# A change to a kernel

A Trainium2 kernel in raw Bass. Each change is traced through the code before it is run; then its result is given, and at the end why.

## The inputs

From the reference program:

~~~python
kernel_name = 'mk_conv_preact_d2_conv_nchw256_r2_41809a'
~~~

The reference program's inputs, by name, type and shape:

~~~text
x: float32 [16, 128, 32, 32]
L0_conv_g1: float32 [128]
L0_conv_w_qkv: float32 [384, 128]
L0_conv_mem_kv: float32 [2, 4, 32, 4]
L0_conv_w_out: float32 [128, 128]
L0_conv_b_out: float32 [128]
L0_conv_g2: float32 [128]
L1_conv_expert_weight: float32 [3, 128, 128, 3, 3]
L1_conv_rconv_w: float32 [16, 128]
L1_conv_rconv_b: float32 [16]
L1_conv_fc_w: float32 [384, 256]
L1_conv_fc_b: float32 [384]
~~~

## The kernel

This version passes the check below. Parts that the changes do not touch are left out, as marked.

~~~python
from contextlib import ExitStack
import concourse.bass as bass
from concourse import mybir
F32 = mybir.dt.float32
F32R = mybir.dt.float32r
ALU = mybir.AluOpType
ACT = mybir.ActivationFunctionType
AX = mybir.AxisListType
def attention_condconv_kernel(
    nc: bass.Bass,
    x: bass.AP,
    g1: bass.AP,
    w_qkv: bass.AP,
    mem_kv: bass.AP,
    w_out: bass.AP,
    b_out: bass.AP,
    g2: bass.AP,
    expert_weight: bass.AP,
    rconv_w: bass.AP,
    rconv_b: bass.AP,
    fc_w: bass.AP,
    fc_b: bass.AP,
    out: bass.AP,
):
    B, C, H, W = x.shape
    N = H * W
    NT = N // 128
    _, HEADS, DH, MEM = mem_kv.shape
    HID = HEADS * DH
    K, CO, _, KH, KW = expert_weight.shape
    TAPS = KH * KW
    RC = rconv_w.shape[0]
    SP = 4
    CELL = (H // SP) * (W // SP)
    RF = RC * SP * SP
    GC = C // 32
    HH = H // 2
    QKV = 3 * HID
    QK = 2 * HID
    CEXT = C + 2
    GN_EPS, NORM_MIN = 1e-5, 1e-12
    assert C == 128 and HID == 128 and CO == 128 and HH * W == 512 and RF <= 512 and B % 2 == 0
    x_d = x.rearrange("b c h w -> b c (h w)")
    out_d = out.rearrange("b c h w -> b c (h w)")
    ctx = ExitStack()
    with ctx:
        def sb(name, shape, dt=F32):
            return ctx.enter_context(nc.sbuf_tensor(name, shape, dt))
        def psum(name, shape):
            return ctx.enter_context(nc.psum_tensor(name, shape, F32))
        def sem(name):
            return ctx.enter_context(nc.semaphore(name))
# ... lines 53 to 73 left out
        expert_raw = sb("expert_raw", [128, K, C * TAPS])
        experts = sb("experts", [128, K, TAPS * CO])
        rconv_raw = sb("rconv_raw", [RC, C])
        rconv_t = sb("rconv_t", [128, RC])
# ... lines 78 to 132 left out
        gate_n = sb("gate_n", [128, K])
        w_second = sb("w_second", [128, TAPS * CO])
        w_full = sb("w_full", [128, TAPS * CO])
        w_hi = [sb(f"w_hi{p}", [128, TAPS, CO], F32R) for p in range(2)]
        w_lo = [sb(f"w_lo{p}", [128, TAPS, CO], F32R) for p in range(2)]
        img_hi = [sb(f"img_hi{p}", [128, H, W], F32R) for p in range(2)]
        img_lo = [sb(f"img_lo{p}", [128, H, W], F32R) for p in range(2)]
# ... lines 140 to 144 left out
        result = [spare[:, N * p:N * p + N] for p in range(2)]
        w_first = spare[:, 2 * N:2 * N + TAPS * CO]
        ps_conv = [psum(f"ps_conv{h}", [128, 512]) for h in range(2)]
        ps_qkv = [psum(f"ps_qkv{h}", [128, 512]) for h in range(2)]
        ps_y = psum("ps_y", [128, 1024])
# ... lines 150 to 158 left out
        setup_act = sem("setup_act")
        expert_tiles = sem("expert_tiles")
        experts_ready = [sem(f"experts_ready{n}") for n in range(2)]
        xa_loaded = [sem(f"xa_loaded{p}") for p in range(2)]
        xb_loaded = [sem(f"xb_loaded{p}") for p in range(2)]
# ... lines 164 to 249 left out
        def tile(t):
            return slice(128 * t, 128 * t + 128)
        def half(h):
            return slice(512 * h, 512 * h + 512)
        def image(flat):
            return flat.rearrange("p (h w) -> p h w", w=W)
        def within(b):
            return not isinstance(b, int) or b < B
        def past(b, n):
            return not isinstance(b, int) or b >= n
        def slot_count(b, p):
            return 8 * (b - p) + 16
        OLDEST = 4
        STEPS = B + 5
        FIRST, LAST = 9, B - 1
        def run_steps(eng, step):
            for t in range(-1, FIRST):
                step(t, t % 2)
            with eng.Fori(FIRST, LAST - 1, 2) as i:
                step(i, FIRST % 2)
                step(i + 1, 1 - FIRST % 2)
            for t in range(LAST, STEPS):
                step(t, t % 2)
        GAP = 3
        def columns(j):
            if not isinstance(j, int):
                return slice(0, 2)
            return slice(0 if j < B else 1, 2 if j >= GAP else 1)
        def turn(part, t, p, age):
            j = t - age
            if not isinstance(j, int) or 0 <= j < B + GAP:
                part(j, (p - age) % 2)
        def do(part, t, p, age, *args):
            b = t - age
            if not isinstance(b, int) or 0 <= b < B:
                part(b, (p - age) % 2, *args)
        def once(part, t, at, *args):
            if isinstance(t, int) and t == at:
                part(*args)
        block = ctx.enter_context(nc.Block())
        @block.sync
        def _(sp):
            def load_xa(b, p):
                if past(b, 2):
                    sp.wait_ge(x1_done, b - 1)
                    sp.wait_ge(x1_hi_done, b - 1)
                sp.dma_start(xa[p][:, :], x_d[b]).then_inc(xa_loaded[p], 16)
            def load_xb(b, p):
                if past(b, 2):
                    sp.wait_ge(x2_done, b - 1)
                sp.dma_start(xb[p][:, :], x_d[b]).then_inc(xb_loaded[p], 16)
            def store(b, p):
                sp.wait_ge(result_done, 2 * (b + 1))
                sp.dma_start(out_d[b], result[p]).then_inc(stored[p], 16)
            def flat(img):
                return img[:, :, :].bitcast(F32).rearrange("p h w -> p (h w)")
            def shift_images(b, p):
                sp.wait_ge(img_hi_done, b + 1)
                sp.dma_start(flat(left_hi[p])[:, 1:N], flat(img_hi[p])[:, 0:N - 1]).then_inc(shifted[p], 16)
                sp.dma_start(flat(right_hi[p])[:, 0:N - 1], flat(img_hi[p])[:, 1:N]).then_inc(shifted[p], 16)
                sp.wait_ge(img_lo_done, b + 1)
                sp.dma_start(flat(left_lo[p])[:, 1:N], flat(img_lo[p])[:, 0:N - 1]).then_inc(shifted[p], 16)
                sp.dma_start(flat(right_lo[p])[:, 0:N - 1], flat(img_lo[p])[:, 1:N]).then_inc(shifted[p], 16)
            def load_constants():
                sp.dma_start(wqkv_raw[:, :, :], w_qkv.rearrange("(s o) c -> o s c", s=3)).then_inc(consts_loaded, 16)
                sp.dma_start(g1_c[:, :], g1.rearrange("(c a) -> c a", a=1)).then_inc(consts_loaded, 16)
                sp.dma_start(mem_c[:, :, :], mem_kv.rearrange("s h d m -> (h d) s m")).then_inc(consts_loaded, 16)
                sp.dma_start(wout_raw[:, :], w_out).then_inc(consts_loaded, 16)
                sp.dma_start(bias_raw[:, :], b_out.rearrange("(a c) -> a c", a=1).to_broadcast((128, C))).then_inc(consts_loaded, 16)
                sp.dma_start(rconv_raw[:, :], rconv_w).then_inc(consts_loaded, 16)
            def load_late_constants():
                sp.dma_start(g2_c[:, :], g2.rearrange("(c a) -> c a", a=1)).then_inc(late_consts_loaded, 16)
                sp.dma_start(rconv_bias[:, :], rconv_b.rearrange("(a r) -> a r", a=1).to_broadcast((128, RC))).then_inc(late_consts_loaded, 16)
                sp.dma_start(fc[:, :, 0:RF], fc_w.rearrange("(k c) j -> c k j", k=K)).then_inc(late_consts_loaded, 16)
                sp.dma_start(fc[:, :, RF:RF + 1], fc_b.rearrange("(k c a) -> c k a", k=K, a=1), allow_slow_non_contiguous=True).then_inc(late_consts_loaded, 16)
                sp.dma_start(expert_raw[:, :, :], expert_weight.rearrange("k o c i j -> o k (c i j)")).then_inc(experts_loaded, 16)
            def step(t, p):
                once(load_late_constants, t, 1)
                once(load_constants, t, 0)
                do(load_xa, t, p, -1)
                do(load_xb, t, p, 2)
                do(shift_images, t, p, 3)
                do(store, t, p, 4)
            run_steps(sp, step)
            for p in range(2):
                sp.wait_ge(stored[p], 16 * (B // 2))
        CONSTS, LATE_CONSTS = 16 * 6, 16 * 4
        EXPERT_GROUPS = [(k, first, min(4, TAPS - first)) for k in range(K) for first in range(0, TAPS, 4)]
        EXPERT_FILLS = len(EXPERT_GROUPS)
# ... lines 339 to 376 left out
            def gn1_shift(b, p):
                pool.wait_ge(rstd_done, b + 1)
                nc.gpsimd.tensor_tensor(shift1[p][:, :], nmean[p][:, 0:1], rstd[p][:, 0:1], ALU.mult).then_inc(shift1_done, 1)
            def normalise1(b, p):
                pool.wait_ge(xa_loaded[p], slot_count(b, p))
                if past(b, 1):
                    pool.wait_ge(x1_lo_done, b)
                    pool.wait_ge(x_t_ps, 2 * b)
                pool.wait_ge(shift1_done, b + 1).then_inc(x1_started, 1)
                nc.gpsimd.tensor_scalar(x1[:, :], xa[p][:, :], rstd[p][:, 0:1], shift1[p][:, :], ALU.mult, ALU.add).then_inc(x1_done, 1)
            def low1(b, p):
                pool.wait_ge(x1_done, b + 1)
                pool.wait_ge(x1_hi_done, b + 1)
                if past(b, 1):
                    pool.wait_ge(qkv_ps, NT * b)
                nc.gpsimd.tensor_tensor(x1_lo[:, :], x1[:, :], x1_hi[:, :].bitcast(F32), ALU.subtract).then_inc(x1_lo_done, 1)
            def rms1(b, p):
                pool.wait_ge(ssq1_done, b + 1)
                if past(b, 1):
                    pool.wait_ge(qkv_done, NT * b)
                    pool.wait_ge(x_scaled_done, b)
                nc.gpsimd.tensor_tensor(scale1[:, :], ssq1[:, :], minus_half[:, :], ALU.pow).then_inc(scale1_done, 1)
            def x_scale(b, p):
                pool.wait_ge(x_nt_done, 2 * (b + 1))
                pool.wait_ge(scale1_done, b + 1)
                nc.gpsimd.tensor_tensor(x_nt[p][:, :, 0:C], x_nt[p][:, :, 0:C],
                                        scale1[:, :].unsqueeze(2).to_broadcast((128, NT, C)),
                                        ALU.mult).then_inc(x_scaled_done, 1)
            def q_normalise(b, p):
                pool.wait_ge(q_rsum_done, b + 1)
                nc.gpsimd.tensor_tensor(q_exp[:, :, :], q_exp[:, :, :],
                                        q_rsum[:, :].unsqueeze(2).to_broadcast((128, NT * HEADS, DH)),
                                        ALU.mult).then_inc(q_norm_done, 1)
            def rms2(b, p):
                pool.wait_ge(ssq2_done, b + 1)
                if past(b, 1):
                    pool.wait_ge(y_scaled_done, 2 * b)
                nc.gpsimd.tensor_tensor(scale2[:, :], ssq2[:, :], minus_half[:, :], ALU.pow).then_inc(scale2_done, 1)
# ... lines 415 to 424 left out
            def filters_low(b, p):
                pool.wait_ge(w_full_done, b + 1)
                pool.wait_ge(w_hi_done, b + 1)
                if past(b, 2):
                    pool.wait_ge(conv_ps, 2 * (b - 1))
                nc.gpsimd.tensor_tensor(w_lo[p][:, :, :].rearrange("p t o -> p (t o)"), w_full[:, :],
                                        w_hi[p][:, :, :].bitcast(F32).rearrange("p t o -> p (t o)"),
                                        ALU.subtract).then_inc(w_lo_done, 1)
            def image_edges(b, p):
                pool.wait_ge(shifted[p], 32 * (b - p) + 64)
                for img, column in ((left_hi, 0), (left_lo, 0), (right_hi, W - 1), (right_lo, W - 1)):
                    last = nc.gpsimd.tensor_tensor(img[p][:, :, column:column + 1], zeros[:, :].unsqueeze(2), zeros[:, :].unsqueeze(2), ALU.add)
                last.then_inc(edges_done, 1)
# ... lines 438 to 451 left out
        def _(act):
            act.wait_ge(setup_dve, 1)
            nc.scalar.activation(wqk_hi[:, :], wqkv_t[:, 0:QK], ACT.Copy).then_inc(setup_act, 1)
            def squares1(b, p, h):
                act.wait_ge(x_t_ps, 2 * b + h + 1)
                if past(b, 1):
                    act.wait_ge(ssq1_done, b)
                    act.wait_ge(ssq1_sum_done, 2 * b)
                for t in range(NT // 2 * h, NT // 2 * (h + 1)):
                    last = nc.scalar.activation(squares[:, tile(t)], ps_qkv[h][:, tile(t % (NT // 2))], ACT.Square,
                                                accum_out=ssq1_sum[:, t:t + 1])
                last.then_inc(ssq1_sum_done, 1)
            def x_copy(b, p, h):
                if past(b, 2):
                    act.wait_ge(k_x_ps, b - 1)
                act.wait_ge(ssq1_sum_done, 2 * b + h + 1)
                nc.scalar.activation(x_nt[p][:, NT // 2 * h:NT // 2 * (h + 1), 0:C],
                                     ps_qkv[h][:, :].rearrange("p (t c) -> p t c", c=C), ACT.Copy).then_inc(x_nt_done, 1)
            def high1(b, p):
                act.wait_ge(shift1_done, b + 1)
                act.wait_ge(xa_loaded[p], slot_count(b, p))
                if past(b, 1):
                    act.wait_ge(qkv_ps, NT * b)
                    act.wait_ge(x1_lo_done, b)
                nc.scalar.activation(x1_hi[:, :], xa[p][:, :], ACT.Identity, bias=shift1[p][:, :], scale=rstd[p][:, 0:1]).then_inc(x1_hi_done, 1)
            def qkv_evacuate(b, p, t):
                if t == 0:
                    act.wait_ge(scale1_done, b + 1)
                    if past(b, 1):
                        act.wait_ge(k_sub_done, b)
                        act.wait_ge(q_sub_done, b)
                act.wait_ge(qkv_ps, NT * b + t + 1)
                nc.scalar.activation(qk[:, t, :], ps_qkv[t % 2][:, 0:QK], ACT.Copy, scale=scale1[:, t:t + 1]).then_inc(qkv_done, 1)
            def memk_exponent(b, p):
                act.wait_ge(memk_sub_done, b + 1)
                nc.scalar.activation(memk_exp[0:MEM, :], memk_exp[0:MEM, :], ACT.Exp).then_inc(memk_exp_done, 1)
            def k_exponent(b, p):
                act.wait_ge(k_sub_done, b + 1)
                nc.scalar.activation(k_exp[:, :, :], k_exp[:, :, :], ACT.Exp).then_inc(k_exp_done, 1)
            def q_exponent(b, p):
                act.wait_ge(q_sub_done, b + 1)
                nc.scalar.activation(q_exp[:, :, :], q_exp[:, :, :], ACT.Exp).then_inc(q_exp_done, 1)
            def k_x_evacuate(b, p):
                act.wait_ge(k_x_ps, b + 1)
                if past(b, 1):
                    act.wait_ge(x_k_ps, b)
                    act.wait_ge(k_rsum_done, b)
                nc.scalar.activation(k_x[:, :], ps_att[:, 0:CEXT], ACT.Copy).then_inc(k_x_done, 1)
            def x_k_evacuate(b, p):
                act.wait_ge(x_k_ps, b + 1)
                if past(b, 1):
                    act.wait_ge(context_ps, b)
                nc.scalar.activation(x_k[:, :], ps_att[:, 0:HID], ACT.Copy).then_inc(x_k_done, 1)
            def q_evacuate(b, p, h):
                if past(b, 2):
                    act.wait_ge(y_ps, b - 1)
                act.wait_ge(q_t_ps, 2 * b + h + 1)
                nc.scalar.activation(q_t[p][:, half(h)], ps_y[:, half(h)], ACT.Copy).then_inc(q_t_done, 1)
            def squares2(b, p):
                act.wait_ge(y_ps, b + 1)
                if past(b, 1):
                    act.wait_ge(ssq2_done, b)
                    act.wait_ge(ssq2_sum_done, b)
                    act.wait_ge(y_t_ps, 2 * b)
                for t in range(NT):
                    last = nc.scalar.activation(y_scaled[:, t, :], ps_y[:, tile(t)], ACT.Square, accum_out=ssq2_sum[:, t:t + 1])
                last.then_inc(ssq2_sum_done, 1)
            def y_scale(b, p, h):
                act.wait_ge(scale2_done, b + 1)
                act.wait_ge(ssq2_sum_done, b + 1)
                for t in range(NT // 2 * h, NT // 2 * (h + 1)):
                    last = nc.scalar.activation(y_scaled[:, t, :], ps_y[:, tile(t)], ACT.Copy, scale=scale2[:, t:t + 1])
                last.then_inc(y_scaled_done, 1)
            def image_high(b, p):
                act.wait_ge(nmean_done, b + GAP + 1)
                if past(b, 2):
                    act.wait_ge(conv_ps, 2 * (b - 1))
                nc.scalar.activation(img_hi[p][:, :, :], image(x2[p][:, :]), ACT.Identity, bias=nmean[(p + GAP) % 2][:, 1:2]).then_inc(img_hi_done, 1)
            def gate_exponent(b, p):
                act.wait_ge(route_zr_done, b + 1)
                nc.scalar.activation(route_e[:, :], route_zr[:, :], ACT.Exp, scale=-1.0).then_inc(route_e_done, 1)
            def filters_first(b, p):
                if not past(b, 1):
                    act.wait_ge(experts_ready[0], (EXPERT_FILLS + 1) // 2)
                    act.wait_ge(experts_ready[1], EXPERT_FILLS // 2)
                act.wait_ge(gate_n_done, b + 1)
                if past(b, 1):
                    act.wait_ge(w_second_done, b)
                nc.scalar.activation(w_first, experts[:, 0, :], ACT.Copy, scale=gate_n[:, 0:1]).then_inc(w_first_done, 1)
            def filters_high(b, p):
                act.wait_ge(w_full_done, b + 1)
                if past(b, 2):
                    act.wait_ge(conv_ps, 2 * (b - 1))
                nc.scalar.activation(w_hi[p][:, :, :].rearrange("p t o -> p (t o)"), w_full[:, :], ACT.Copy).then_inc(w_hi_done, 1)
            def results(b, p, h):
                if not past(b, 1):
                    act.wait_ge(expert_tiles, EXPERT_FILLS)
                act.wait_ge(gmean2_done, b + 1)
                act.wait_ge(conv_ps, 2 * b + h + 1)
                if past(b, 2):
                    act.wait_ge(stored[p], slot_count(b - 2, p))
                nc.scalar.activation(result[p][:, half(h)], ps_conv[h][:, :], ACT.Identity, bias=gmean2[p][:, :]).then_inc(result_done, 1)
            def expert_evacuate(n):
                k, first, taps = EXPERT_GROUPS[n]
                act.wait_ge(expert_tiles, n + 1)
                nc.scalar.activation(experts[:, k, first * CO:(first + taps) * CO], ps_conv[n % 2][:, 0:taps * CO], ACT.Copy).then_inc(experts_ready[n % 2], 1)
            def step(t, p):
                do(gate_exponent, t, p, 4)
                do(qkv_evacuate, t, p, 2, 4)
                do(qkv_evacuate, t, p, 2, 5)
                do(filters_first, t, p, 4)
                do(qkv_evacuate, t, p, 2, 6)
                do(qkv_evacuate, t, p, 2, 7)
                do(results, t, p, 5, 0)
                once(expert_evacuate, t, 3, 6)
                once(expert_evacuate, t, 2, 4)
                do(filters_high, t, p, 4)
                do(q_exponent, t, p, 2)
                do(y_scale, t, p, 3, 0)
                do(y_scale, t, p, 3, 1)
                do(high1, t, p, 1)
                do(squares1, t, p, 1, 0)
                do(memk_exponent, t, p, 2)
                do(k_exponent, t, p, 2)
                do(squares1, t, p, 1, 1)
                do(x_copy, t, p, 1, 0)
                do(results, t, p, 5, 1)
                do(k_x_evacuate, t, p, 2)
                do(x_copy, t, p, 1, 1)
                do(x_k_evacuate, t, p, 2)
                do(q_evacuate, t, p, 2, 0)
                once(expert_evacuate, t, 1, 0)
                do(qkv_evacuate, t, p, 1, 0)
                once(expert_evacuate, t, 3, 8)
                do(qkv_evacuate, t, p, 1, 1)
                do(q_evacuate, t, p, 2, 1)
                do(image_high, t, p, 3)
                do(qkv_evacuate, t, p, 1, 2)
                do(qkv_evacuate, t, p, 1, 3)
                do(squares2, t, p, 2)
                once(expert_evacuate, t, 1, 2)
            run_steps(act, step)
        @block.vector
        def _(dve):
            v = nc.vector
            def constants():
                dve.wait_ge(consts_loaded, CONSTS)
                dve.wait_ge(setup_pe, 1)
                v.tensor_scalar(wqkv_t[:, :], ps_y[:, 0:QKV], g1_c[:, :], None, ALU.mult)
                v.tensor_copy(rconv_t[:, :], ps_y[:, 512:512 + RC]).then_inc(setup_dve, 1)
                dve.wait_ge(setup_act, 1)
                v.tensor_tensor(wqk_lo[:, :], wqkv_t[:, 0:QK], wqk_hi[:, :].bitcast(F32), ALU.subtract).then_inc(setup_dve, 1)
                dve.wait_ge(setup_pe, 2)
                v.tensor_copy(wout_t[:, :], ps_att[:, 0:C])
                v.tensor_copy(memk_t[:, :], ps_att[0:MEM, 128:256])
                v.tensor_copy(memv_t[0:MEM, :], ps_att[0:MEM, 256:384])
                v.tensor_scalar(bias_share[:, :], bias_raw[:, :], 1.0 / HEADS, None, ALU.mult)
                v.tensor_reduce(memk_max[:, :], mem_c[:, 0, :], AX.X, ALU.max).then_inc(setup_dve, 1)
                dve.wait_ge(setup_dve, 3)
            def gn1_stats(b, p):
                dve.wait_ge(xa_loaded[p], slot_count(b, p))
                if past(b, 1):
                    dve.wait_ge(meanvar1_done, b)
                for h in range(2):
                    last = v.bn_stats(stats1[:, h, :], xa[p][:, half(h)])
                last.then_inc(stats1_done, 1)
            def gn1_aggregate(b, p):
                if past(b, 1):
                    dve.wait_ge(gmean_ps, b)
                    dve.wait_ge(spread_done, b)
                dve.wait_ge(stats1_done, b + 1).then_inc(stats1_read, 1)
                v.bn_aggr(meanvar[:, 0, :], stats1[:, :, :].rearrange("p h s -> p (h s)")).then_inc(meanvar1_done, 1)
            def means(j, p):
                dve.wait_ge(gmean_ps, j + 1)
                if past(j, 2) and within(j - 2):
                    dve.wait_ge(shift1_done, j - 1)
                if past(j, 2 + GAP):
                    dve.wait_ge(img_hi_done, j - 1 - GAP)
                    dve.wait_ge(img_lo_done, j - 1 - GAP)
                c = columns(j)
                v.tensor_scalar(nmean[p][:, c], ps_stat[:, c], -1.0, None, ALU.mult).then_inc(nmean_done, 1)
            def differences(j, p):
                dve.wait_ge(nmean_done, j + 1)
                c = columns(j)
                v.tensor_tensor(dev[:, c], meanvar[:, c, 0], nmean[p][:, c], ALU.add).then_inc(dev_done, 1)
            def spreads(j, p):
                dve.wait_ge(dev_done, j + 1)
                if past(j, 1):
                    dve.wait_ge(gvar_ps, j)
                c = columns(j)
                for i in range(c.start, c.stop):
                    last = v.scalar_tensor_tensor(spread[:, i:i + 1], dev[:, i:i + 1], dev[:, i:i + 1], meanvar[:, i, 1:2], ALU.mult, ALU.add)
                last.then_inc(spread_done, 1)
            def variances(j, p):
                dve.wait_ge(gvar_ps, j + 1)
                if past(j, 1):
                    dve.wait_ge(rstd_done, j)
                c = columns(j)
                v.tensor_scalar(gvar[:, c], ps_stat[:, c], GN_EPS, None, ALU.add).then_inc(gvar_done, 1)
            def rms1(b, p):
                dve.wait_ge(ssq1_sum_done, 2 * (b + 1))
                if past(b, 1):
                    dve.wait_ge(scale1_done, b)
                v.tensor_scalar(ssq1[:, :], ssq1_sum[:, :], 1.0 / C, NORM_MIN ** 2 / C, ALU.mult, ALU.max).then_inc(ssq1_done, 1)
            def k_halves(b, p):
                dve.wait_ge(qkv_done, NT * (b + 1))
                if past(b, 1):
                    dve.wait_ge(k_quarter_done, b)
                k = qk[:, :, HID:2 * HID]
                v.tensor_tensor(k_half[:, :, :], k[:, 0:NT // 2, :], k[:, NT // 2:NT, :], ALU.max).then_inc(k_half_done, 1)
            def k_quarters(b, p):
                dve.wait_ge(k_half_done, b + 1)
                if past(b, 1):
                    dve.wait_ge(k_part_done, b)
                v.tensor_tensor(k_quarter[:, :, :], k_half[:, 0:NT // 4, :], k_half[:, NT // 4:NT // 2, :], ALU.max).then_inc(k_quarter_done, 1)
            def k_partial_max(b, p):
                dve.wait_ge(k_quarter_done, b + 1)
                if past(b, 1):
                    dve.wait_ge(k_part_ps, b)
                v.tensor_tensor(k_max_part[:, :], k_quarter[:, 0, :], k_quarter[:, 1, :], ALU.max).then_inc(k_part_done, 1)
            def k_maximum(b, p):
                dve.wait_ge(k_part_ps, b + 1)
                if past(b, 1):
                    dve.wait_ge(k_max_all_done, b)
                v.tensor_reduce(k_max[:, :], ps_att[:, 0:128], AX.X, ALU.max).then_inc(k_max_done, 1)
            def k_maximum_all(b, p):
                dve.wait_ge(k_max_done, b + 1)
                if past(b, 1):
                    dve.wait_ge(k_shift_ps, b)
                v.tensor_scalar(k_max_all[:, :], k_max[:, :], memk_max[:, :], None, ALU.max).then_inc(k_max_all_done, 1)
            def k_subtract(b, p):
                dve.wait_ge(k_shift_ps, b + 1)
                if past(b, 1):
                    dve.wait_ge(context_ps, b)
                v.tensor_tensor(memk_exp[0:MEM, :], memk_t[:, :], ps_att[0:MEM, 0:HID], ALU.subtract).then_inc(memk_sub_done, 1)
                v.tensor_tensor(k_exp[:, :, :], qk[:, :, HID:2 * HID],
                                ps_att[:, 0:HID].unsqueeze(1).to_broadcast((128, NT, HID)), ALU.subtract).then_inc(k_sub_done, 1)
            def q_maximum(b, p):
                q = qk[:, :, 0:HID].rearrange("p t (h d) -> p t h d", h=HEADS)
                dve.wait_ge(qkv_done, NT * (b + 1))
                if past(b, 1):
                    dve.wait_ge(q_sub_done, b)
                v.tensor_reduce(q_max[:, :].rearrange("p (t h) -> p t h", h=HEADS), q, AX.X, ALU.max).then_inc(q_max_done, 1)
            def q_subtract(b, p):
                q = qk[:, :, 0:HID].rearrange("p t (h d) -> p t h d", h=HEADS)
                dve.wait_ge(q_max_done, b + 1)
                if past(b, 1):
                    dve.wait_ge(q_t_ps, 2 * b)
                v.tensor_tensor(q_exp[:, :, :].rearrange("p (t h) d -> p t h d", h=HEADS), q,
                                q_max[:, :].rearrange("p (t h) -> p t h", h=HEADS).unsqueeze(3).to_broadcast((128, NT, HEADS, DH)),
                                ALU.subtract).then_inc(q_sub_done, 1)
            def q_sums(b, p):
                dve.wait_ge(q_exp_done, b + 1)
                if past(b, 1):
                    dve.wait_ge(q_rsum_done, b)
                v.tensor_reduce(q_sum[:, :], q_exp[:, :, :], AX.X, ALU.add).then_inc(q_sum_done, 1)
            def q_reciprocal(b, p):
                dve.wait_ge(q_sum_done, b + 1)
                if past(b, 1):
                    dve.wait_ge(q_norm_done, b)
                v.reciprocal(q_rsum[:, :], q_sum[:, :]).then_inc(q_rsum_done, 1)
            def k_sums(b, p):
                dve.wait_ge(k_x_done, b + 1)
                if past(b, 1):
                    dve.wait_ge(mix_done, b)
                v.reciprocal(k_rsum[:, :], k_x[:, C:C + 1]).then_inc(k_rsum_done, 1)
            def context_mask(b, p):
                dve.wait_ge(context_ps, b + 1)
                if past(b, 1):
                    dve.wait_ge(mix_ps, b)
                v.tensor_tensor(context[:, :], ps_att[:, 0:HID], head_mask[:, :], ALU.mult).then_inc(context_done, 1)
            def mix_evacuate(b, p):
                dve.wait_ge(mix_ps, b + 1)
                dve.wait_ge(k_rsum_done, b + 1)
                if past(b, 2):
                    dve.wait_ge(y_ps, b - 1)
                v.scalar_tensor_tensor(mix[p][:, :], ps_att[:, 0:C], k_rsum[:, :], bias_share[:, :], ALU.mult, ALU.add).then_inc(mix_done, 1)
            def rms2_mean(b, p):
                dve.wait_ge(ssq2_sum_done, b + 1)
                if past(b, 1):
                    dve.wait_ge(scale2_done, b)
                v.tensor_scalar(ssq2[:, :], ssq2_sum[:, :], 1.0 / C, NORM_MIN ** 2 / C, ALU.mult, ALU.max).then_inc(ssq2_done, 1)
            def residual1(b, p):
                if not past(b, 1):
                    dve.wait_ge(late_consts_loaded, LATE_CONSTS)
                dve.wait_ge(y_t_ps, 2 * (b + 1))
                dve.wait_ge(xb_loaded[p], slot_count(b, p))
                if past(b, 2):
                    dve.wait_ge(img_hi_done, b - 1)
                    dve.wait_ge(img_lo_done, b - 1)
                    dve.wait_ge(pooled_done, b - 1)
                v.scalar_tensor_tensor(x2[p][:, :], ps_y[:, :], g2_c[:, :], xb[p][:, :], ALU.mult, ALU.add).then_inc(x2_done, 1)
            def gn2_stats(b, p):
                dve.wait_ge(x2_done, b + 1)
                if past(b, 1):
                    dve.wait_ge(meanvar2_done, b)
                for h in range(2):
                    last = v.bn_stats(stats2[:, h, :], x2[p][:, half(h)])
                last.then_inc(stats2_done, 1)
            def gn2_aggregate(b, p):
                if past(b, 1):
                    dve.wait_ge(gmean_ps, b + GAP)
                    dve.wait_ge(spread_done, b + GAP)
                dve.wait_ge(stats2_done, b + 1).then_inc(stats2_read, 1)
                v.bn_aggr(meanvar[:, 1, :], stats2[:, :, :].rearrange("p h s -> p (h s)")).then_inc(meanvar2_done, 1)
            def gn2_pool(b, p):
                dve.wait_ge(x2_done, b + 1)
                if past(b, 1):
                    dve.wait_ge(pooled_c_done, b)
                v.tensor_reduce(pooled[:, :].rearrange("p (i j) -> p i j", j=SP),
                                x2[p][:, :].rearrange("p (i a j b) -> p i j a b", i=SP, j=SP, b=W // SP), AX.XY, ALU.add).then_inc(pooled_done, 1)
            def gn2_centre(b, p):
                dve.wait_ge(nmean_done, b + GAP + 1)
                dve.wait_ge(pooled_done, b + 1)
                if past(b, 1):
                    dve.wait_ge(route_prod_done, b)
                v.tensor_scalar(pooled_c[:, :], pooled[:, :], 1.0 / CELL, nmean[(p + GAP) % 2][:, 1:2], ALU.mult, ALU.add).then_inc(pooled_c_done, 1)
            def image_low(b, p):
                dve.wait_ge(nmean_done, b + GAP + 1)
                dve.wait_ge(img_hi_done, b + 1)
                if past(b, 2):
                    dve.wait_ge(conv_ps, 2 * (b - 1))
                v.scalar_tensor_tensor(img_lo[p][:, :, :], image(x2[p][:, :]), nmean[(p + GAP) % 2][:, 1:2],
                                       img_hi[p][:, :, :].bitcast(F32), ALU.add, ALU.subtract).then_inc(img_lo_done, 1)
            def route_bias(b, p):
                dve.wait_ge(route_y_ps, b + 1)
                if past(b, 1):
                    dve.wait_ge(route_sum_done, b)
                v.tensor_tensor(route_y[:, 0:RF].rearrange("p (r s) -> p r s", s=SP * SP),
                                ps_stat[:, 0:RF].rearrange("p (r s) -> p r s", s=SP * SP),
                                rconv_bias[:, :].unsqueeze(2).to_broadcast((128, RC, SP * SP)), ALU.add).then_inc(route_y_done, 1)
            def route_sums(b, p):
                dve.wait_ge(route_y_done, b + 1)
                if past(b, 1):
                    dve.wait_ge(route_sum_done, b)
                    dve.wait_ge(route_zr_done, b)
                for k in range(K):
                    last = v.scalar_tensor_tensor(route_terms[:, k, :], route_y[:, :], 0.0, fc[:, k, :], ALU.max, ALU.mult,
                                                  accum_out=route_sum[:, k:k + 1])
                last.then_inc(route_sum_done, 1)
            def route_relu(b, p):
                dve.wait_ge(route_sum_done, b + 1)
                if past(b, 1):
                    dve.wait_ge(route_e_done, b)
                v.tensor_scalar(route_zr[:, :], route_sum[:, :], 0.0, None, ALU.max).then_inc(route_zr_done, 1)
            def gate_sum(b, p):
                dve.wait_ge(route_e_done, b + 1)
                if past(b, 1):
                    dve.wait_ge(gate_done, b)
                v.tensor_scalar(route_d[:, :], route_e[:, :], 1.0, None, ALU.add).then_inc(route_d_done, 1)
            def gate_reciprocal(b, p):
                dve.wait_ge(route_d_done, b + 1)
                if past(b, 1):
                    dve.wait_ge(gate_n_done, b)
                v.reciprocal(gate[:, :], route_d[:, :]).then_inc(gate_done, 1)
            def gate_scale(b, p):
                dve.wait_ge(gate_done, b + 1)
                dve.wait_ge(rstd_done, b + GAP + 1)
                if past(b, 1):
                    dve.wait_ge(w_full_done, b)
                    dve.wait_ge(w_first_done, b)
                v.tensor_scalar(gate_n[:, :], gate[:, :], rstd[(p + GAP) % 2][:, 1:2], None, ALU.mult).then_inc(gate_n_done, 1)
            def expert_evacuate(n):
                k, first, taps = EXPERT_GROUPS[n]
                dve.wait_ge(expert_tiles, n + 1)
                v.tensor_copy(experts[:, k, first * CO:(first + taps) * CO], ps_conv[n % 2][:, 0:taps * CO]).then_inc(experts_ready[n % 2], 1)
            def filters_second(b, p):
                if not past(b, 1):
                    dve.wait_ge(experts_ready[0], (EXPERT_FILLS + 1) // 2)
                    dve.wait_ge(experts_ready[1], EXPERT_FILLS // 2)
                dve.wait_ge(gate_n_done, b + 1)
                dve.wait_ge(w_first_done, b + 1)
                if past(b, 1):
                    dve.wait_ge(w_full_done, b)
                v.scalar_tensor_tensor(w_second[:, :], experts[:, 1, :], gate_n[:, 1:2], w_first, ALU.mult, ALU.add).then_inc(w_second_done, 1)
            def filters_third(b, p):
                dve.wait_ge(w_second_done, b + 1)
                if past(b, 1):
                    dve.wait_ge(w_hi_done, b)
                    dve.wait_ge(w_lo_done, b)
                v.scalar_tensor_tensor(w_full[:, :], experts[:, 2, :], gate_n[:, 2:3], w_second[:, :], ALU.mult, ALU.add).then_inc(w_taps_done, 1)
            def filters_centre(b, p):
                dve.wait_ge(w_taps_done, b + 1)
                centre = w_full[:, CO * (TAPS // 2):CO * (TAPS // 2 + 1)]
                v.tensor_tensor(centre, centre, ident[:, :], ALU.add).then_inc(w_full_done, 1)
            def gn2_mean(b, p):
                dve.wait_ge(nmean_done, b + GAP + 1)
                if past(b, 2):
                    dve.wait_ge(result_done, 2 * (b - 1))
                v.tensor_scalar(gmean2[p][:, :], nmean[(p + GAP) % 2][:, 1:2], -1.0, None, ALU.mult).then_inc(gmean2_done, 1)
            def step(t, p):
                do(q_subtract, t, p, 2)
                do(k_maximum, t, p, 2)
                do(k_maximum_all, t, p, 2)
                do(k_subtract, t, p, 2)
                do(q_sums, t, p, 2)
                do(q_reciprocal, t, p, 2)
                do(residual1, t, p, 3)
                do(gn2_stats, t, p, 3)
                do(rms1, t, p, 1)
                do(gn2_aggregate, t, p, 3)
                do(gn2_pool, t, p, 3)
                turn(means, t, p, 0)
                do(k_sums, t, p, 2)
                turn(differences, t, p, 0)
                do(gn2_centre, t, p, 3)
                turn(spreads, t, p, 0)
                do(context_mask, t, p, 2)
                turn(variances, t, p, 0)
                do(mix_evacuate, t, p, 2)
                once(expert_evacuate, t, 1, 1)
                do(gn2_mean, t, p, 4)
                once(constants, t, 0)
                do(gn1_stats, t, p, -1)
                once(expert_evacuate, t, 3, 7)
                do(route_bias, t, p, 3)
                once(expert_evacuate, t, 2, 5)
                do(route_sums, t, p, 3)
                do(route_relu, t, p, 3)
                do(rms2_mean, t, p, 2)
                do(gate_sum, t, p, 3)
                do(gate_reciprocal, t, p, 3)
                do(gate_scale, t, p, 3)
                do(image_low, t, p, 3)
                do(gn1_aggregate, t, p, -1)
                do(filters_second, t, p, 3)
                once(expert_evacuate, t, 1, 3)
                do(k_halves, t, p, 1)
                do(filters_third, t, p, 3)
                do(q_maximum, t, p, 1)
                do(k_quarters, t, p, 1)
                do(filters_centre, t, p, 3)
                do(k_partial_max, t, p, 1)
            run_steps(dve, step)
        @block.tensor
        def _(pe):
            mm = nc.tensor.matmul
            tr = nc.tensor.transpose
            def constants():
                pe.wait_ge(pool_consts, 1)
                pe.wait_ge(consts_loaded, CONSTS)
                for s in range(3):
                    tr(ps_y[:, tile(s)], wqkv_raw[:, s, :], ident[:, :])
                tr(ps_y[:, 512:512 + RC], rconv_raw[:, :], ident[0:RC, 0:RC]).then_inc(setup_pe, 1)
                tr(ps_att[:, 0:C], wout_raw[:, :], ident[:, :])
                tr(ps_att[0:MEM, 128:256], mem_c[:, 0, :], ident[:, :])
                tr(ps_att[0:MEM, 256:384], mem_c[:, 1, :], ident[:, :]).then_inc(setup_pe, 1)
                pe.wait_ge(setup_dve, 3)
            def expert_transpose(n):
                k, first, taps = EXPERT_GROUPS[n]
                if n == 0:
                    pe.wait_ge(experts_loaded, 16)
                if n >= 2:
                    pe.wait_ge(experts_ready[n % 2], n // 2)
                by_tap = expert_raw[:, k, :].rearrange("o (c t) -> o t c", t=TAPS)
                for tap in range(first, first + taps):
                    last = tr(ps_conv[n % 2][:, tile(tap - first)], by_tap[:, tap, :], ident[:, :])
                last.then_inc(expert_tiles, 1)
            def group_means(j, p):
                if not past(j, 1):
                    pe.wait_ge(pool_consts, 1)
                if within(j):
                    pe.wait_ge(meanvar1_done, j + 1)
                if past(j, GAP):
                    pe.wait_ge(meanvar2_done, j + 1 - GAP)
                if past(j, GAP + 1):
                    pe.wait_ge(route_y_done, j - GAP)
                elif past(j, 1):
                    pe.wait_ge(gvar_done, j)
                c = columns(j)
                mm(ps_stat[:, c], group_avg[:, :], meanvar[:, c, 0], start=True, stop=True).then_inc(gmean_ps, 1)
            def group_variances(j, p):
                pe.wait_ge(spread_done, j + 1)
                c = columns(j)
                mm(ps_stat[:, c], group_avg[:, :], spread[:, c], start=True, stop=True).then_inc(gvar_ps, 1)
            def x_transpose(b, p, h):
                pe.wait_ge(x1_done, b + 1)
                if past(b, 1):
                    pe.wait_ge(qkv_done, NT * b)
                for t in range(NT // 2):
                    last = tr(ps_qkv[h][:, tile(t)], x1[:, tile(NT // 2 * h + t)], ident[:, :])
                last.then_inc(x_t_ps, 1)
            def project(b, p, t):
                if t == 0:
                    pe.wait_ge(x1_lo_done, b + 1)
                    pe.wait_ge(x1_hi_done, b + 1)
                if t < 2:
                    pe.wait_ge(x_nt_done, 2 * b + t + 1)
                if t >= 2:
                    pe.wait_ge(qkv_done, NT * b + t - 1)
                o = ps_qkv[t % 2][:, 0:QK]
                mm(o, x1_hi[:, tile(t)], wqk_hi[:, :], start=True, stop=False)
                mm(o, x1_hi[:, tile(t)], wqk_lo[:, :], start=False, stop=False)
                mm(o, x1_lo[:, tile(t)], wqk_hi[:, :], start=False, stop=True).then_inc(qkv_ps, 1)
            def k_part_transpose(b, p):
                pe.wait_ge(k_part_done, b + 1)
                if past(b, 1):
                    pe.wait_ge(mix_done, b)
                tr(ps_att[:, 0:128], k_max_part[:, :], ident[:, :]).then_inc(k_part_ps, 1)
            def k_shift(b, p):
                pe.wait_ge(k_max_all_done, b + 1)
                mm(ps_att[:, 0:HID], k_max_all[:, :].to_broadcast((128, 128)), ident[:, :], start=True, stop=True).then_inc(k_shift_ps, 1)
            def key_contexts(b, p):
                pe.wait_ge(memk_exp_done, b + 1)
                pe.wait_ge(k_exp_done, b + 1)
                pe.wait_ge(x_scaled_done, b + 1)
                mm(ps_att[:, 0:CEXT], memk_exp[:, :], mem_ones[:, :], start=True, stop=False)
                for t in range(NT):
                    last = mm(ps_att[:, 0:CEXT], k_exp[:, t, :], x_nt[p][:, t, :], start=False, stop=(t == NT - 1))
                last.then_inc(k_x_ps, 1)
            def key_context_transpose(b, p):
                pe.wait_ge(k_x_done, b + 1)
                tr(ps_att[:, 0:HID], k_x[:, 0:C], ident[:, :]).then_inc(x_k_ps, 1)
            def contexts(b, p):
                pe.wait_ge(x_k_done, b + 1)
                mm(ps_att[:, 0:HID], memv_t[:, :], memk_exp[:, :], start=True, stop=False)
                mm(ps_att[:, 0:HID], wqkv_t[:, QK:QKV], x_k[:, :], start=False, stop=True).then_inc(context_ps, 1)
            def mixes(b, p):
                pe.wait_ge(context_done, b + 1)
                mm(ps_att[:, 0:C], context[:, :], wout_t[:, :], start=True, stop=True).then_inc(mix_ps, 1)
            def q_transpose(b, p, h):
                pe.wait_ge(q_norm_done, b + 1)
                if past(b, 1):
                    pe.wait_ge(x2_done, b)
                for t in range(NT // 2):
                    tt = NT // 2 * h + t
                    last = tr(ps_y[:, tile(tt)], q_exp[:, HEADS * tt:HEADS * (tt + 1), :].rearrange("p h d -> p (h d)"), ident[:, :])
                last.then_inc(q_t_ps, 1)
            def outputs(b, p):
                pe.wait_ge(mix_done, b + 1)
                pe.wait_ge(q_t_done, 2 * (b + 1))
                if past(b, 1):
                    pe.wait_ge(x2_done, b)
                for t in range(NT):
                    last = mm(ps_y[:, tile(t)], q_t[p][:, tile(t)], mix[p][:, :], start=True, stop=True)
                last.then_inc(y_ps, 1)
            def y_transpose(b, p, h):
                pe.wait_ge(y_scaled_done, 2 * b + h + 1)
                for t in range(NT // 2 * h, NT // 2 * (h + 1)):
                    last = tr(ps_y[:, tile(t)], y_scaled[:, t, :], ident[:, :])
                last.then_inc(y_t_ps, 1)
            def routing(b, p):
                pe.wait_ge(route_prod_done, b + 1)
                pe.wait_ge(rstd_done, b + GAP + 1)
                mm(ps_stat[:, 0:RF], rstd[(p + GAP) % 2][:, 1:2].to_broadcast((128, 128)), route_prod[:, :, :].rearrange("p r s -> p (r s)"),
                   start=True, stop=True).then_inc(route_y_ps, 1)
            TAP_ORDER = [TAPS // 2] + [tap for tap in range(TAPS) if tap != TAPS // 2]
            def convolution(b, p):
                pe.wait_ge(w_lo_done, b + 1)
                pe.wait_ge(img_lo_done, b + 1)
                pe.wait_ge(img_hi_done, b + 1)
                pe.wait_ge(edges_done, b + 1)
                for h in range(2):
                    if past(b, 1):
                        pe.wait_ge(result_done, 2 * (b - 1) + h + 1)
                    n = 0
                    for tap in TAP_ORDER:
                        down = tap // KW - 1
                        top, bottom = max(HH * h, -down), min(HH * (h + 1), H - down)
                        hi, lo = ((left_hi, left_lo), (img_hi, img_lo), (right_hi, right_lo))[tap % KW]
                        into = ps_conv[h][:, W * (top - HH * h):W * (bottom - HH * h)]
                        for weight, pixels in ((w_hi[p], hi[p]), (w_hi[p], lo[p]), (w_lo[p], hi[p])):
                            last = mm(into, weight[:, tap, :], pixels[:, top + down:bottom + down, :],
                                      start=(n == 0), stop=(n == 3 * TAPS - 1))
                            n += 1
                            if n == 3 * TAPS:
                                last.then_inc(conv_ps, 1)
                            yield
            def step(t, p):
                convolving = not isinstance(t, int) or OLDEST <= t < OLDEST + B
                products = convolution(t - OLDEST, (p - OLDEST) % 2) if convolving else iter(())
                def conv(n):
                    for _ in range(n):
                        next(products, None)
                conv(1)
                once(expert_transpose, t, 2, 6)
                conv(3)
                once(expert_transpose, t, 3, 8)
                conv(2)
                do(key_contexts, t, p, 2)
                do(project, t, p, 1, 0)
                conv(2)
                do(q_transpose, t, p, 2, 0)
                do(key_context_transpose, t, p, 2)
                turn(group_means, t, p, 0)
                do(q_transpose, t, p, 2, 1)
                do(contexts, t, p, 2)
                once(expert_transpose, t, 1, 1)
                do(project, t, p, 1, 1)
                conv(1)
                turn(group_variances, t, p, 0)
                do(mixes, t, p, 2)
                do(project, t, p, 1, 2)
                conv(1)
                do(project, t, p, 1, 3)
                do(outputs, t, p, 2)
                once(expert_transpose, t, 1, 2)
                do(routing, t, p, 3)
                conv(4)
                do(project, t, p, 1, 4)
                once(constants, t, 0)
                conv(1)
                do(project, t, p, 1, 5)
                conv(1)
                once(expert_transpose, t, 1, 3)
                conv(6)
                do(project, t, p, 1, 6)
                conv(1)
                do(project, t, p, 1, 7)
                conv(5)
                once(expert_transpose, t, 1, 4)
                once(expert_transpose, t, 1, 5)
                conv(1)
                once(expert_transpose, t, 2, 7)
                conv(14)
                once(expert_transpose, t, 0, 0)
                do(x_transpose, t, p, 0, 0)
                do(x_transpose, t, p, 0, 1)
                do(k_part_transpose, t, p, 1)
                conv(5)
                do(k_shift, t, p, 1)
                conv(5)
                do(y_transpose, t, p, 2, 0)
                do(y_transpose, t, p, 2, 1)
                conv(1)
            run_steps(pe, step)
_INS = ['x', 'L0_conv_g1', 'L0_conv_w_qkv', 'L0_conv_mem_kv', 'L0_conv_w_out', 'L0_conv_b_out', 'L0_conv_g2',
        'L1_conv_expert_weight', 'L1_conv_rconv_w', 'L1_conv_rconv_b', 'L1_conv_fc_w', 'L1_conv_fc_b']
def kernel(**inputs):
    import numpy as _np
    import concourse.bacc as _bacc
    from concourse import mybir as _mybir
    from concourse.bass_utils import run_bass_kernel_spmd as _run
    nc = _bacc.Bacc("TRN2", target_bir_lowering=False, num_devices=1)
    arrays, args = {}, []
    for name in _INS:
        a = _np.ascontiguousarray(inputs[name])
        arrays[f"in_{name}_dram"] = a
        args.append(nc.dram_tensor(f"in_{name}_dram", a.shape, _mybir.dt.from_np(a.dtype), kind="ExternalInput").ap())
    shape = inputs["x"].shape
    args.append(nc.dram_tensor("out_0_dram", shape, _mybir.dt.float32, kind="ExternalOutput").ap())
    attention_condconv_kernel(nc, *args)
    r = _run(nc, [arrays], core_ids=[0])
    return r.results[0]["out_0_dram"]
~~~

## The check

Each version is built for the chip and then run in the instruction-level simulator with its race detector on. The run must end, and the outputs must be finite and agree with the reference within bounds. A version can fail by a data race, a semaphore race, a deadlock, NaN or inf, wrong values, a read of memory that it has not written, or a refusal by the build. The simulator fills memory that was never written with NaN and refuses most reads of bytes that still belong to an earlier tile.

## Change 1, to the kernel above

~~~diff
--- before.py
+++ after.py
@@ -563,8 +563,8 @@
                 do(qkv_evacuate, t, p, 2, 6)
                 do(qkv_evacuate, t, p, 2, 7)
                 do(results, t, p, 5, 0)
-                once(expert_evacuate, t, 3, 6)
                 once(expert_evacuate, t, 2, 4)
+                once(expert_evacuate, t, 2, 5)
                 do(filters_high, t, p, 4)
                 do(q_exponent, t, p, 2)
                 do(y_scale, t, p, 3, 0)
@@ -581,15 +581,19 @@
                 do(x_k_evacuate, t, p, 2)
                 do(q_evacuate, t, p, 2, 0)
                 once(expert_evacuate, t, 1, 0)
+                once(expert_evacuate, t, 1, 1)
                 do(qkv_evacuate, t, p, 1, 0)
-                once(expert_evacuate, t, 3, 8)
                 do(qkv_evacuate, t, p, 1, 1)
                 do(q_evacuate, t, p, 2, 1)
                 do(image_high, t, p, 3)
+                once(expert_evacuate, t, 2, 6)
+                once(expert_evacuate, t, 2, 7)
+                once(expert_evacuate, t, 2, 8)
                 do(qkv_evacuate, t, p, 1, 2)
                 do(qkv_evacuate, t, p, 1, 3)
                 do(squares2, t, p, 2)
                 once(expert_evacuate, t, 1, 2)
+                once(expert_evacuate, t, 1, 3)
             run_steps(act, step)
         @block.vector
         def _(dve):
@@ -811,10 +815,6 @@
                     dve.wait_ge(w_full_done, b)
                     dve.wait_ge(w_first_done, b)
                 v.tensor_scalar(gate_n[:, :], gate[:, :], rstd[(p + GAP) % 2][:, 1:2], None, ALU.mult).then_inc(gate_n_done, 1)
-            def expert_evacuate(n):
-                k, first, taps = EXPERT_GROUPS[n]
-                dve.wait_ge(expert_tiles, n + 1)
-                v.tensor_copy(experts[:, k, first * CO:(first + taps) * CO], ps_conv[n % 2][:, 0:taps * CO]).then_inc(experts_ready[n % 2], 1)
             def filters_second(b, p):
                 if not past(b, 1):
                     dve.wait_ge(experts_ready[0], (EXPERT_FILLS + 1) // 2)
@@ -859,13 +859,10 @@
                 do(context_mask, t, p, 2)
                 turn(variances, t, p, 0)
                 do(mix_evacuate, t, p, 2)
-                once(expert_evacuate, t, 1, 1)
                 do(gn2_mean, t, p, 4)
                 once(constants, t, 0)
                 do(gn1_stats, t, p, -1)
-                once(expert_evacuate, t, 3, 7)
                 do(route_bias, t, p, 3)
-                once(expert_evacuate, t, 2, 5)
                 do(route_sums, t, p, 3)
                 do(route_relu, t, p, 3)
                 do(rms2_mean, t, p, 2)
@@ -875,7 +872,6 @@
                 do(image_low, t, p, 3)
                 do(gn1_aggregate, t, p, -1)
                 do(filters_second, t, p, 3)
-                once(expert_evacuate, t, 1, 3)
                 do(k_halves, t, p, 1)
                 do(filters_third, t, p, 3)
                 do(q_maximum, t, p, 1)
@@ -1024,9 +1020,7 @@
                     for _ in range(n):
                         next(products, None)
                 conv(1)
-                once(expert_transpose, t, 2, 6)
                 conv(3)
-                once(expert_transpose, t, 3, 8)
                 conv(2)
                 do(key_contexts, t, p, 2)
                 do(project, t, p, 1, 0)
@@ -1036,35 +1030,37 @@
                 turn(group_means, t, p, 0)
                 do(q_transpose, t, p, 2, 1)
                 do(contexts, t, p, 2)
-                once(expert_transpose, t, 1, 1)
+                once(expert_transpose, t, 2, 6)
+                once(expert_transpose, t, 2, 7)
+                once(expert_transpose, t, 2, 8)
                 do(project, t, p, 1, 1)
                 conv(1)
                 turn(group_variances, t, p, 0)
                 do(mixes, t, p, 2)
+                once(expert_transpose, t, 1, 0)
+                once(expert_transpose, t, 1, 1)
                 do(project, t, p, 1, 2)
                 conv(1)
                 do(project, t, p, 1, 3)
                 do(outputs, t, p, 2)
+                do(routing, t, p, 3)
                 once(expert_transpose, t, 1, 2)
-                do(routing, t, p, 3)
+                once(expert_transpose, t, 1, 3)
                 conv(4)
                 do(project, t, p, 1, 4)
                 once(constants, t, 0)
                 conv(1)
                 do(project, t, p, 1, 5)
                 conv(1)
-                once(expert_transpose, t, 1, 3)
                 conv(6)
                 do(project, t, p, 1, 6)
                 conv(1)
                 do(project, t, p, 1, 7)
-                conv(5)
                 once(expert_transpose, t, 1, 4)
                 once(expert_transpose, t, 1, 5)
+                conv(5)
                 conv(1)
-                once(expert_transpose, t, 2, 7)
                 conv(14)
-                once(expert_transpose, t, 0, 0)
                 do(x_transpose, t, p, 0, 0)
                 do(x_transpose, t, p, 0, 1)
                 do(k_part_transpose, t, p, 1)
~~~

### Trace

1. The diff, hunk by hunk.
 - ACT `step`, first hunk: `expert_evacuate` 6 at t=3 is removed before `filters_high`; 4 and 5 now stand there at t=2.
 - ACT `step`, second hunk: 0 and 1 stand before `qkv_evacuate(…,0)` at t=1. The t=3 call for 8 goes. 6, 7, 8 come at t=2 after `image_high`, before `qkv_evacuate(…,2)`. 2 and 3 come at the end of t=1.
 - DVE: its `expert_evacuate` and the calls for 1, 3, 5, 7 are removed. ACT now reads both `ps_conv[0]` and `ps_conv[1]` and increments both `experts_ready`.
 - PE `step`: transposes 6, 7, 8 stand at t=2 between `contexts` and `project(…,1)`. 0 and 1 are at t=1 after `mixes`. 2 and 3 follow `routing`. 4 and 5 follow `project(…,7)`. The former places are removed.

2. Counts. `filters_third` reads `experts[:, 2, :]`, and the calls run n=0..8, so K=3. TAPS=9 gives starts 0, 4, 8 per k, that is groups of 4, 4, 1 taps and 9 fills. Even n uses `ps_conv[0]` and `experts_ready[0]`, odd n the other pair. Totals are 5 and 4, which match `(EXPERT_FILLS + 1) // 2` and `EXPERT_FILLS // 2`. Each n is transposed once and evacuated once.

3. The removed DVE block: its only wait was `dve.wait_ge(expert_tiles, n + 1)`, and ACT's version carries the same wait. Does a DVE reader lose order on `experts`? `filters_second` waits both `experts_ready` totals, and `filters_third` follows `w_second_done`. The operands are legal: ACT reads PSUM and writes SBUF fp32. This closes.

4. Loading: does transpose 0 find `expert_raw`? At n=0 PE has `pe.wait_ge(experts_loaded, 16)`, and SP issues that load in its step 1 as the last of `load_late_constants`, before any wait in that step. Steps -1 and 0 of SP issue loads for b=0 and b=1 with no waits. Closed by that wait.

5. Step t=1 by hand. PE: `project(0,0)`, `group_means(1)`, `project(0,1)`, `group_variances(1)`, transposes 0 and 1, `project(0,2)`, `project(0,3)`, transposes 2 and 3, then projects 4 to 7, transposes 4 and 5, `x_transpose(1)`, `k_part_transpose(0)` and `k_shift(0)`.
 ACT: `high1(0)`, `squares1`, `x_copy(0,0)`, `x_copy(0,1)`, evacuations 0 and 1, `qkv_evacuate(0,0..3)`, evacuations 2 and 3.

6. Does step 1 lock? Evacuation 0 waits `expert_tiles` 1. PE gets there after `group_variances(1)`, which waits `spread_done` 2 from DVE; the printed DVE chain means, differences, spreads for j=1 needs gmean_ps 2, given by PE beforehand. Evacuations 0 and 1 then run, and `qkv_evacuate(0,0)` and `(0,1)` have qkv_ps 1 and 2. `project(0,2)` waits qkv_done 1 and `project(0,3)` qkv_done 2: both met. Transpose 2 waits `experts_ready[0]` >= 1 and 3 waits `experts_ready[1]` >= 1: both met by evacuations 0 and 1.

7. `project(0,4)` and `(0,5)` wait qkv_done 3 and 4, given by ACT's evacuations 2 and 3 of qkv. ACT then does expert evacuations 2 and 3 (tiles 3 and 4 are already made) and enters t=2. `qkv_evacuate(0,4)` and `(0,5)` release `project(0,6)` (qkv_done 5) and `(0,7)` (qkv_done 6). Transposes 4 and 5 wait counts 2 and 2, met by 0, 2 and 1, 3. ACT's evacuations 4 and 5 bring the counts to 3 and 3. No lock so far.

8. Step t=2 on PE, in order: `key_contexts(0)`, `project(1,0)`, `q_transpose(0,0)`, `key_context_transpose(0)`, `group_means(2)`, `q_transpose(0,1)`, `contexts(0)`, transposes 6, 7, 8, then `project(1,1)`.
 The waits of the three transposes come from `pe.wait_ge(experts_ready[n % 2], n // 2)`: n=6 needs `experts_ready[0]` >= 3, n=7 needs `experts_ready[1]` >= 3, n=8 needs `experts_ready[0]` >= 4.
 After evacuations 0, 2, 4 the first is 3, so 6 goes. After 1, 3, 5 the second is 3, so 7 goes. The fourth increment of `experts_ready[0]` can come only from evacuation 6.

9. Where does ACT issue evacuation 6? In t=2 the order after `q_evacuate(0,0)` is `qkv_evacuate(1,0)`, `qkv_evacuate(1,1)`, `q_evacuate(0,1)`, (`image_high` has b=-1 and is skipped), then 6, 7, 8. So `qkv_evacuate(1,1)` must pass first.
 Its wait is `act.wait_ge(qkv_ps, NT * b + t + 1)`, with NT=8 (N = H·W = 1024): 8 + 1 + 1 = 10.

10. Who can bring `qkv_ps` to 10? Only `project` increments it. `project(0,·)` gives 8 and `project(1,0)` gives 9; the tenth is `project(1,1)`, which PE issues after transpose 8. Could PE pass the wait? A wait in an engine's stream holds what follows. The Trainium skill's PSUM page has the ScalarE queue as strict FIFO and matmuls starting in program order, with only weight loads pulled ahead, so neither engine can step around it.
 The cycle: transpose 8 waits for evacuation 6; evacuation 6 stands behind `qkv_evacuate(1,1)`; that waits for `project(1,1)`; that stands behind transpose 8.

11. Could another engine break it? With the DVE function gone, ACT is the only printed incrementer of `experts_ready`, and `qkv_ps` has only `project`. Parts of the Pool code are left out, but GpSimd evacuating PSUM is excluded by the Trainium skill, and nothing printed hands it these semaphores. In the earlier code 8 was transposed at t=3, so this meeting did not occur.

12. Remaining places. A race before the stall? Two fills of one bank are separated by the `experts_ready` wait, and ACT's read is separated by `expert_tiles`; the two banks are separate [128, 512] tensors. Convolution begins at t=4 and is never reached. Each of the `experts_ready` counters has one engine incrementing it in order, so no ambiguous wait appears.

13. Weighing: fills 0 to 7 order cleanly, and the run then stops in step 2 with PE at `experts_ready[0]` >= 4 (value 3) and ACT at `qkv_ps` >= 10 (value 9). This holds on every schedule and no earlier fault was found. The forecast is a deadlock.

Verdict before the run: it deadlocks (chance of passing: 2 in 100).

### Result

The version deadlocked.

~~~text
DeadlockException: Deadlock detected!
simulate(): machine quiescent with 45 timeline(s) still parked — deadlock:
  core 0 I-2276: parked on SemWait { wait: SyncWait { sync_type: semaphore, id: 127, ant_name: Some("gvar_ps"), wait_mode: sem_ge_imm, wait_value: Some(3), wait_reg: None }, receive_overhead_ns: 11 }
  core 0 I-325: parked on SemWait { wait: SyncWait { sync_type: semaphore, id: 128, ant_name: Some("gvar_done"), wait_mode: sem_ge_imm, wait_value: Some(3), wait_reg: None }, receive_overhead_ns: 8 }
  core 0 I-3936: parked on SemWait { wait: SyncWait { sync_type: semaphore, id: 109, ant_name: Some("experts_ready0"), wait_mode: sem_ge_imm, wait_value: Some(4), wait_reg: None }, receive_overhead_ns: 29 }
  core 0 I-73: parked on SemWait { wait: SyncWait { sync_type: semaphore, id: 135, ant_name: Some("x1_done"), wait_mode: sem_ge_imm, wait_value: Some(3), wait_reg: None }, receive_overhead_ns: 0 }
  core 0 I-908: parked on SemWait { wait: SyncWait { sy
~~~

## Trying a fix

Steps 8 to 10 found this: `experts_ready0` at 4 is transpose 8's wait, `gvar_ps` at 3 is `variances` behind it. The message is cut before ACT's `qkv_ps` line. Repair: transpose 8 after `project(1,1)`; transposes 6 and 7 need only earlier evacuations and stay.

~~~diff
--- before.py
+++ after.py
@@ -1033,6 +1033,6 @@
                 once(expert_transpose, t, 2, 6)
                 once(expert_transpose, t, 2, 7)
+                do(project, t, p, 1, 1)
                 once(expert_transpose, t, 2, 8)
-                do(project, t, p, 1, 1)
                 conv(1)
                 turn(group_variances, t, p, 0)
~~~

`project(1,1)` brings `qkv_ps` to 10, so ACT passes `qkv_evacuate(1,1)` and `q_evacuate(0,1)`, then evacuation 6 gives the fourth `experts_ready[0]` and releases transpose 8. `project(1,2)` and `project(1,3)` need `qkv_done` 9 and 10, both given before evacuation 6. Fill order and counts 5 and 4 are unchanged, and each later increment stays ordered after the wait. The remaining risk is a fault in steps never reached or an alias in left-out lines. Chance of passing: 91 in 100.

The patched version passed the check.

The run ended and its values passed, which bears out the forecast; it was not run on a chip. One swap on PE cures the fault, with no wait weakened. The patch gives up only transpose 8's place before `project(1,1)`; all evacuations remain on ACT, with 6 to 8 together at t=2. The printed code shows no other place to mend. The aliases in left-out lines that the forecast feared caused no failure.

## Why change 1 failed

The rule is the code's: a wait holds everything later on its engine, so a fill's slot-free wait must not stand ahead of work that the evacuating engine needs before it frees the slot. The first kernel kept to it: transpose 8 and evacuation 6 both came at t=3, and the `project` calls that ACT needed before that evacuation were issued at t=2. The semaphores cannot advance on a chip either, so the unpatched version would hang there too (not run).

The trace in hindsight. The trace's forecast of a deadlock was right. Steps 8 to 10 decided it and hold. The message settles that transposes 6 and 7 passed, as step 8 had it. The `qkv_ps` wait for 10 is not in the printed part of the message, but recounts correctly as 8 + 1 + 1. Step 11 leaned on partly left-out Pool code, though the printed incrementers suffice. The patched version passed, so no second fault was hidden behind the first.

To carry over. When fills or evacuations of a ring of slots are moved within or between in-order engines, take each fill's slot-free wait, find the evacuation that supplies it, and check that no earlier wait on the evacuating engine needs, directly or through another engine, work issued after that fill.
